# A change to a kernel

A Trainium2 kernel in raw Bass. Each change is traced through the code before it is run; then its result is given, and at the end why.

## The inputs

From the reference program:

~~~python
kernel_name = 'mk_flamingo_gated_d4_seqx_r8_1d4021'
~~~

The reference program's inputs, by name, type and shape:

~~~text
x: float32 [8, 256, 128]
ctx_1024: float32 [8, 256, 128]
mask_BxS2_if0: int32 [8, 256]
g_xattn: float32 [4]
g_ffn: float32 [4]
L0_ffn_ew: float32 [6, 3]
L0_ffn_act_w: float32 [6]
L0_ffn_We: float32 [20, 128, 128]
L0_ffn_be: float32 [20, 128]
L0_ffn_Wq: float32 [6, 128, 128]
L0_ffn_Wk: float32 [6, 128, 128]
L0_ffn_Wv: float32 [6, 128, 128]
L0_ffn_Wo: float32 [6, 128, 128]
L0_ffn_ln_g: float32 [128]
L0_ffn_ln_b: float32 [128]
L1_xattn_ln_gamma: float32 [128]
L1_xattn_ln_beta: float32 [128]
L1_xattn_w_q: float32 [128, 1024]
L1_xattn_w_kv: float32 [128, 2048]
L1_xattn_w_out: float32 [1024, 128]
L1_xattn_b_out: float32 [128]
L1_xattn_gate: float32 [1]
L1_ffn_clip_x: float32 [1]
L1_ffn_clip_down: float32 [1]
L1_ffn_w_gate: float32 [352, 128]
L1_ffn_w_up: float32 [352, 128]
L1_ffn_w_down: float32 [128, 352]
L2_xattn_W: float32 [128, 128]
L2_xattn_b: float32 [128]
L2_ffn_w1: float32 [512, 128]
L2_ffn_b1: float32 [512]
L2_ffn_w2: float32 [128, 512]
L2_ffn_b2: float32 [128]
L3_xattn_Wq: float32 [128, 128]
L3_xattn_bq: float32 [128]
L3_xattn_Wk: float32 [128, 128]
L3_xattn_bk: float32 [128]
L3_xattn_Wv: float32 [128, 128]
L3_xattn_bv: float32 [128]
L3_xattn_Wo: float32 [128, 128]
L3_xattn_bo: float32 [128]
L3_ffn_r1_w: float32 [64, 134]
L3_ffn_r1_b: float32 [64]
L3_ffn_r2_w: float32 [32, 64]
L3_ffn_w_up: float32 [32, 512, 128]
L3_ffn_w_down: float32 [32, 128, 256]
L3_ffn_a_up: float32 [16, 256, 128]
L3_ffn_a_down: float32 [16, 128, 128]
~~~

## The kernel

This version passes the check below. Parts that the changes do not touch are left out, as marked.

~~~python
from contextlib import ExitStack
import numpy as np
import concourse.bass as bass
from concourse import mybir
from concourse.alu_op_type import AluOpType as ALU
F32 = mybir.dt.float32
BF16 = mybir.dt.bfloat16
F32R = mybir.dt.float32r
U32 = mybir.dt.uint32
I32 = mybir.dt.int32
ACT = mybir.ActivationFunctionType
AX = mybir.AxisListType.X
RMAX = bass.bass_isa.ReduceOp.max
ds = bass.ds
P = 128
B, S, D = 8, 256, 128
NT = B * S // P
# ... lines 18 to 21 left out
class Flow:
# ... lines 23 to 34 left out
    def own(self, sem):
        n = self.name
        self.parts_in, self.kept = sem(n + "_parts_in"), sem(n + "_kept")
        self.stk_full, self.stk_hi, self.stk_done = sem(n + "_stk_full"), sem(n + "_stk_hi"), sem(n + "_stk_done")
        self.nmax_full, self.nmax_out = sem(n + "_nmax_full"), sem(n + "_nmax_out")
        self.top_in = [sem(n + "_top_in_first"), sem(n + "_top_in_second")]
        self.slots_in = [sem(f"{n}_slots_in_{k}") for k in range(self.ring)]
# ... lines 42 to 106 left out
def flamingo(nc, T, out):
    with ExitStack() as ctx:
        def sb(name, shape, dt=F32, scope=ctx):
            return scope.enter_context(nc.sbuf_tensor(name, shape, dt))
        sems = {}
        def sem(name):
            if name not in sems:
                sems[name] = ctx.enter_context(nc.semaphore(name))
            return sems[name]
        banks = ctx.enter_context(nc.psum_tensor("bank", [P, 8, 512], F32))
        bank = [banks[:, i, :] for i in range(8)]
        bank16 = [b.bitcast(BF16) for b in bank]
        ident = sb("ident", [P, P])
# ... lines 120 to 128 left out
        V = sb("V", [P, NT * 16 * 32])
# ... lines 130 to 163 left out
        stage_done = sem("stage_done")
        dma_in = sem("dma_in")
        dma_out = sem("dma_out")
        full = {"A": sem("full_act"), "D": sem("full_dve")}
        evac = {"A": sem("evac_act"), "D": sem("evac_dve")}
        ln_ask, ln_answer = sem("ln_ask"), sem("ln_answer")
        dve_chain, act_chain, pool_chain = sem("dve_chain"), sem("act_chain"), sem("pool_chain")
        sm_full, max_done = sem("sm_full"), sem("max_done")
        for L in attentions:
            L.own(sem)
        st_full, exp_done, pv_done, norm_done = sem("st_full"), sem("exp_done"), sem("pv_done"), sem("norm_done")
        ot_free, rt_full = sem("ot_free"), sem("rt_full")
        mean_ask, mean_full = sem("mean_ask"), sem("mean_full")
        class Seat:
# ... lines 178 to 187 left out
            def link(self, ins):
                self.links += 1
                ins.then_inc(self.chain, 1)
                self.eng.wait_ge(self.chain, self.links)
            def barrier(self):
                self.barriers += 1
                self.eng.drain().then_inc(stage_done, 1)
                self.eng.wait_ge(stage_done, 5 * self.barriers)
            def settle(self):
                for who in "AD":
                    if self.emptied[who]:
                        self.eng.wait_ge(evac[who], self.emptied[who])
            def follow(self):
                for who in "AD":
                    past = [c for w, c in self.uses[:-3] if w == who]
                    if past:
                        self.eng.wait_ge(evac[who], past[-1])
# ... lines 205 to 209 left out
            def fill(self, who):
                j = self.next_bank(who)
                if j >= 8:
                    w, c = self.uses[j - 8]
                    self.eng.wait_ge(evac[w], c)
                return j % 8
            def take(self, who, me):
                j = self.next_bank(who)
                if who != me:
                    return None
                self.eng.wait_ge(full[me], self.emptied[me])
                return j % 8
        def rstd_dve(v, var, n, eps, scale):
# ... lines 223 to 225 left out
            d.drain().then_inc(ln_ask, 1)
# ... lines 227 to 236 left out
        def bc(ap, shape):
            return ap.to_broadcast(shape)
# ... lines 239 to 265 left out
        t_full, t_done, u_full, u_done = sem("t_full"), sem("t_done"), sem("u_full"), sem("u_done")
        y_full, y_done = sem("y_full"), sem("y_done")
        wd_in, w_full, w_hi, w_done = sem("wd_in"), sem("w_full"), sem("w_hi"), sem("w_done")
# ... lines 269 to 299 left out
        def flow_pool(g, L, base):
            e = g.eng
            for kind, u, j in L.events():
# ... lines 303 to 320 left out
                elif kind == "S" and L.node:
# ... lines 322 to 326 left out
                    for k in range(2):
# ... lines 328 to 331 left out
                        e.tensor_tensor(lo, node, hi.bitcast(F32), ALU.subtract).then_inc(L.parts_in, 1)
        def flow_pe(p, L, base):
# ... lines 334 to 357 left out
            def mask_a(g):
                if g > Pb + 1:
                    pe.wait_ge(max_done, g - 1)
                for t in range(2):
                    o = t * S + t * P
                    for x in range(2):
                        pe.matmul(bank[L.first(g - Pb) + x][:, o:o + P], identb[:, :], cmask[:, 0, :], start=(t == 0), stop=False,
                                  skip_group_check=True)
            for kind, u, j in L.events():
# ... lines 367 to 369 left out
                if kind == "W":
                    b = turning(kind, u, j)
                    pe.wait_ge(wd_in, 2 * u + 2)
                    for k in range(3):
                        e_ = NODES[u][k][0]
                        w = wd[:, k, :] if k < 2 else Wn[:, 2, u, :]
                        pe.matmul(b[:, k * P:(k + 1) * P], WeT[:, e_, :], w, start=True, stop=True,
                                  skip_group_check=True)
                        last = pe.matmul(b[:, 3 * P + k:3 * P + k + 1], w, beT[:, e_:e_ + 1], start=True, stop=True,
                                         skip_group_check=True)
# ... lines 380 to 489 left out
        def flow_act(a, L, base):
            act = a.eng
            Pb, Ub = base["P"], base["U"]
            place = L.banks()
            for kind, u, j in L.events():
# ... lines 495 to 503 left out
                elif kind == "O":
                    act.wait_ge(pv_done, (Pb + L.pairs * u) // 2 + 2 * (j + 1))
                    act.copy(OT[:].rearrange("p k q -> p (k q)"), bank[4]).then_inc(ot_free, 1)
# ... lines 507 to 540 left out
        def flow_dve(v, L, base):
            d = v.eng
            Pb, Ub = base["P"], base["U"]
            place = L.banks()
            for kind, u, j in L.events():
                g = Pb + L.pairs * u + j
                c, n = u // B, u % B
                if kind == "A":
# ... lines 549 to 551 left out
                    A = banks[:, L.first(j):L.first(j) + 2, :]
# ... lines 553 to 576 left out
                elif kind == "R":
                    q = Ub + L.outs * u + j
                    d.wait_ge(rt_full, q + 1)
                    o = bank[place[kind, u, j]].rearrange("p (t x e) -> p t x e", t=2, e=32)
                    R = Rden[:, :, 0:8].unsqueeze(3)
# ... lines 582 to 586 left out
                    d.tensor_tensor(y.rearrange("p t (x d) -> p t x d", d=L.dh), o[:, :, :, 0:L.dh],
                                    bc(R, [P, 2, 8, L.dh]), ALU.mult).then_inc(norm_done, 1)
                elif kind == "W":
                    b = bank[place[kind, u, j]]
# ... lines 591 to 593 left out
                    for k in range(2):
                        d.scalar_tensor_tensor(out=wst[:, par, k, 1, :], in0=b[:, k * P:(k + 1) * P], scalar=e_[k],
                                               in1=wst[:, par, k, 0, :].bitcast(F32), op0=ALU.mult,
                                               op1=ALU.subtract)
# ... lines 598 to 603 left out
        def setup_sp(s):
            e = s.eng
            e.dma_start(X[:], x_rows).then_inc(dma_in, 16)
            e.dma_start(ident[:], T["c_ident"]).then_inc(dma_in, 16)
            e.dma_start(cmaskf[:], T["c_mask"].rearrange("a p k -> p a k")).then_inc(dma_in, 16)
            e.dma_start(bmean[:], T["c_bmean"]).then_inc(dma_in, 16)
            e.dma_start(gates[:, 0:4], T["g_xattn"].rearrange("(a n) -> a n", a=1).to_broadcast([P, 4])).then_inc(dma_in, 16)
            e.dma_start(gates[:, 4:8], T["g_ffn"].rearrange("(a n) -> a n", a=1).to_broadcast([P, 4])).then_inc(dma_in, 16)
# ... lines 612 to 617 left out
        def setup_dve(v):
            v.eng.wait_ge(dma_in, 16 * v.count("in", N_IN))
            v.link(v.eng.tensor_copy(identb[:], ident[:]))
# ... lines 621 to 628 left out
        def rotate(seat, src, dst, tmp):
            e = seat.eng
            for j in range(2):
# ... lines 632 to 635 left out
                c = bc(rope[:, 0, j, :].unsqueeze(1).unsqueeze(1), sh)
                s = bc(rope[:, 1, j, :].unsqueeze(1).unsqueeze(1), sh)
# ... lines 638 to 641 left out
                e.tensor_tensor(ye, t1, t2, ALU.subtract)
# ... lines 643 to 675 left out
        def l0x_dve(v):
# ... lines 677 to 684 left out
            v.link(d.tensor_tensor(xc, xs, bc(bank[0][:, 0:256].unsqueeze(2), sh), ALU.subtract))
# ... lines 686 to 690 left out
            v.link(d.tensor_tensor(xc, xc, bc(st3[:].unsqueeze(2), sh), ALU.mult))
# ... lines 692 to 715 left out
        def transposes_pe(p, src, who="ADAD"):
            for c, w in enumerate(who):
                p.follow()
                b = p.fill(w)
                for k in range(4):
                    last = p.eng.transpose(bank[b][:, k * P:(k + 1) * P], src(4 * c + k), ident[:, :])
                last.then_inc(full[w], 1)
        def cols_pe(p, weight, srcT, who="ADAD"):
            for c, w in enumerate(who):
                p.follow()
                b = p.fill(w)
                p.eng.matmul(bank[b][0:weight.shape[1], :], weight, srcT[:, c * 512:(c + 1) * 512],
                             start=True, stop=True).then_inc(full[w], 1)
        def rows_pe(p, srcT, weight, who="ADAD"):
            for c, w in enumerate(who):
                p.follow()
                b = p.fill(w)
                for k in range(4):
                    t = 4 * c + k
                    last = p.eng.matmul(bank[b][:, k * P:(k + 1) * P], srcT[:, t * P:(t + 1) * P], weight,
                                        start=True, stop=True, skip_group_check=True)
                last.then_inc(full[w], 1)
        def empty(seat, me, put, who="ADAD"):
            for c, w in enumerate(who):
                b = seat.take(w, me)
                if b is not None:
                    put(c, bank[b][:, :]).then_inc(evac[me], 1)
        def put_plain(seat, me, dst):
            def put(c, b):
                o = dst[:, c * 512:(c + 1) * 512]
                return seat.eng.copy(o, b) if me == "A" else seat.eng.tensor_copy(o, b)
# ... lines 747 to 754 left out
        def put_v(seat, me, L):
            def put(c, b):
                o = v_view(L)[:, 4 * c:4 * c + 4, :, 0:L.dh].rearrange("p t h d -> p (t h) d")
                i = b.rearrange("p (x d) -> p x d", d=L.dh)
                return seat.eng.copy(o, i) if me == "A" else seat.eng.tensor_copy(o, i)
# ... lines 760 to 762 left out
        s1 = ExitStack()
        nodes = sb("nodes", [P, 6, B * S], scope=s1)
        WeT = sb("WeT", [P, 20, D], scope=s1)
        spare = V[:, NT * 8 * 32 + 24 * D:NT * 16 * 32].rearrange("p (a c) -> p a c", c=D)
        WeS, lng = spare[:, 0:6], spare[:, 6:8]
# ... lines 768 to 787 left out
        def row_bc(name, n):
            return T[name].rearrange("(a n) -> a n", a=1).to_broadcast([P, n])
        def l0f_sp(s):
            e = s.eng
            loads = [(WeT[:], T["L0_WeT"]),
# ... lines 793 to 797 left out
                     (ew[:], T["L0_ffn_ew"].rearrange("(a c) k -> a (c k)", a=1).to_broadcast([P, 18])),
# ... lines 799 to 810 left out
        def l0f_pool(g):
# ... lines 812 to 815 left out
            for c in range(6):
                e.tensor_tensor(WeS[:, c], WeS[:, c], bc(ew[:, 3 * c:3 * c + 1], [P, D]), ALU.mult)
                g.link(e.tensor_tensor(Wn[:, 3, c], Wn[:, 3, c], bc(actw[:, c:c + 1], [P, D]), ALU.mult))
# ... lines 819 to 845 left out
        def l0f_dve(v):
# ... lines 847 to 861 left out
            v.link(d.tensor_tensor(Qf[:], Qf[:], bc(lng[:, 0].unsqueeze(1), sh_), ALU.mult))
            v.link(d.tensor_tensor(Qf[:], Qf[:], bc(lng[:, 1].unsqueeze(1), sh_), ALU.add))
# ... lines 864 to 868 left out
        s2 = ExitStack()
# ... lines 870 to 889 left out
        p_full, hi_done, lo_done = sem("p_full"), sem("hi_done"), sem("lo_done")
        vch_full, vch_free = sem("vch_full"), sem("vch_free")
        nm_in, nm_full, nm_free = sem("nm_in"), sem("nm_full"), sem("nm_free")
        l1_sm, l1_max, l1_st, l1_exp, l1_pv = sem("l1_sm"), sem("l1_max"), sem("l1_st"), sem("l1_exp"), sem("l1_pv")
        pair_done, key_sum = sem("pair_done"), sem("key_sum")
        eo_full, eo_copy, et_full, eo_free = sem("eo_full"), sem("eo_copy"), sem("et_full"), sem("eo_free")
        def order1():
            out = [("V", 0, 0), ("V", 0, 1), ("V", 1, 0), ("V", 1, 1)]
            for u in range(-1, UNITS):
                a, b = u + 1 < UNITS, u >= 0
                for j in range(4):
# ... lines 901 to 910 left out
                    if b and j >= 2:
                        out.append(("G", u, j - 2))
                    elif u >= 1 and j == 0:
                        out.append(("G", u - 1, 3))
                    if u >= 2 and u % 2 == 0 and j >= 2:
                        out.append(("E" if j == 2 else "T", u // 2 - 1, 0))
                if a:
                    out.append(("A", u + 1, 3))
                if b:
                    out += [("W", u, 3), ("G", u, 2)]
                if a:
                    out.append(("N", u + 1, 0))
            return out + [("G", UNITS - 1, 3), ("E", B - 1, 0), ("T", B - 1, 0)]
# ... lines 924 to 935 left out
        def l1x_pool(g):
            e = g.eng
            def eye(c):
                return bc(ident[:, c:c + 8].unsqueeze(2), [P, 8, P])
# ... lines 940 to 954 left out
        def l1x_pe(p):
# ... lines 956 to 960 left out
            for kind, u, j in order1():
                g = 4 * u + j
                b, r = u // 2, u % 2
                if kind == "P":
                    if g > 0:
                        pe.wait_ge(lo_done, g)
                    w = slice(((4 * r) + j) * P, ((4 * r) + j + 1) * P)
                    pe.matmul(bank[5][:, 0:S], w_q[:, w], xnT[:, b * S:(b + 1) * S],
                              start=True, stop=True, skip_group_check=True)
                    pe.matmul(bank[5][:, S:2 * S], w_kv[:, w], ctxA[:, b * S:(b + 1) * S],
                              start=True, stop=True, skip_group_check=True).then_inc(p_full, 1)
# ... lines 972 to 981 left out
                elif kind == "A":
# ... lines 983 to 985 left out
                    for t in range(2):
                        for x in range(2):
                            y = qk_hi[64 * x:64 * x + 64, r, j]
                            last = pe.matmul(bank[x][:, t * S:(t + 1) * S], y[:, t * P:(t + 1) * P], y[:, S:2 * S],
                                             start=(t == 0), stop=True, skip_group_check=True)
# ... lines 991 to 999 left out
                elif kind == "B":
# ... lines 1001 to 1005 left out
                    for t in range(2):
                        k = slice(S + t * P, S + (t + 1) * P)
                        for f in range(4):
                            for x in range(2):
                                rs = slice(64 * x, 64 * x + 64)
# ... lines 1011 to 1013 left out
                                last = pe.matmul(bank[2 + x][:, t * S:(t + 1) * S], w, m, start=(t == 0 and f == 0),
                                                 stop=(f == 3), skip_group_check=True)
                    last.then_inc(l1_st, 1)
                elif kind == "W":
# ... lines 1018 to 1023 left out
                    for k in range(2):
                        for x in range(2):
                            pe.matmul(y[64 * x:64 * x + 64, 0:S], Vr[:, u % 8, k, 2 * j + x, :],
                                      Pp[:, g % 4, x, k * S:(k + 1) * S], start=(k == 0), stop=(k == 1),
                                      skip_group_check=True)
                    pe.wait_ge(key_sum, g + 1)
                    for x in range(2):
                        last = pe.matmul(y[64 * x:64 * x + 64, S:2 * S], ones[:, 0:64], Psum[:, g % 2, x, :],
                                         start=True, stop=True, skip_group_check=True)
                    last.then_inc(l1_pv, 1)
                elif kind == "E":
# ... lines 1035 to 1037 left out
                    for c in range(8):
                        last = pe.matmul(bank[6][:, 0:S], w_out[:, c, :], AnT[:, u % 2, c, :], start=(c == 0),
                                         stop=(c == 7), skip_group_check=True)
                    last.then_inc(eo_full, 1)
                elif kind == "T":
                    pe.wait_ge(eo_copy, u + 1)
                    for t in range(2):
                        last = pe.transpose(bank[6][:, S + t * P:S + (t + 1) * P], outT[:, t * P:(t + 1) * P],
                                            ident[:, :])
                    last.then_inc(et_full, 1)
            p.barrier()
        def l1x_act(a):
# ... lines 1050 to 1056 left out
            for kind, u, j in order1():
                g = 4 * u + j
                if kind == "P":
                    act.wait_ge(p_full, g + 1)
                    act.copy(qk_hi[:, u % 2, j, :], bank[5]).then_inc(hi_done, 1)
                elif kind == "V":
                    act.wait_ge(vch_full, 2 * u + j + 1)
                    act.copy(Vr[:, u % 8, j].rearrange("p h d -> p (h d)"), bank[6]).then_inc(vch_free, 1)
# ... lines 1065 to 1070 left out
                elif kind == "E":
                    act.wait_ge(eo_full, u + 1)
                    act.copy(outT[:], bank[6][:, 0:S]).then_inc(eo_copy, 1)
            a.barrier()
        def l1x_dve(v):
# ... lines 1076 to 1083 left out
            v.link(d.tensor_tensor(X[:], X[:], bc(brow[:].unsqueeze(1), [P, NT, D]), ALU.add))
            for kind, u, j in order1():
# ... lines 1086 to 1088 left out
                if kind == "P":
                    d.wait_ge(hi_done, g + 1)
                    d.tensor_tensor(qk_lo[:, r, j, :], bank[5], qk_hi[:, r, j, :].bitcast(F32),
                                    ALU.subtract).then_inc(lo_done, 1)
                elif kind == "A":
# ... lines 1094 to 1097 left out
                    if j == 3:
# ... lines 1099 to 1101 left out
                        top = bc(m.unsqueeze(2), [P, 2, 2, 8])
                        d.tensor_scalar(NMr[:, :, :, 0:8], top, -1.0, None, ALU.mult).then_inc(nm_in, 1)
                        d.wait_ge(nm_in, 3 * u + 1)
                        for x in range(2):
                            d.scalar_tensor_tensor(out=NMr[:, :, x, 8:16], in0=m, scalar=-1.0, in1=NMr[:, :, x, 0:8],
                                                   op0=ALU.mult, op1=ALU.subtract).then_inc(nm_in, 1)
# ... lines 1108 to 1110 left out
                elif kind == "G":
# ... lines 1112 to 1132 left out
        s3 = ExitStack()
# ... lines 1134 to 1156 left out
        all_ask, all_done = sem("all_ask"), sem("all_done")
# ... lines 1158 to 1183 left out
        def round_clip(v, src, dst, tmp, lo, hi):
            d = v.eng
            v.link(d.tensor_scalar(tmp, src, ROUND, ROUND, ALU.add, ALU.subtract))
# ... lines 1187 to 1195 left out
        def everywhere(v, k):
            v.eng.drain().then_inc(all_ask, 1)
            v.eng.wait_ge(all_done, v.count("all"))
        def ffn_dve(v, Q):
# ... lines 1200 to 1202 left out
            top = {"apply_absolute_value": Q.gated}
# ... lines 1204 to 1206 left out
            v.link(d.tensor_reduce(top1[:, 0:1], flat(Qf), AX, ALU.max, **top))
# ... lines 1208 to 1219 left out
            v.link(d.tensor_tensor(W, W, bc(Iw.unsqueeze(2), [fb, 4 * nw, D]), ALU.mult))
# ... lines 1221 to 1227 left out
            if not Q.gated:
                v.link(d.reciprocal(iw1[:, 0], sw1[:, 0]))
                v.link(d.tensor_tensor(b1c[:], b1c[:], iw1[:, 0], ALU.mult))
                v.link(d.tensor_scalar(b1c[:], b1c[:], ROUND, ROUND, ALU.add, ALU.subtract))
# ... lines 1232 to 1235 left out
            for c in range(4):
                for k in range(4):
                    i = 4 * c + k
                    o = hT[0:fb, k, c * 512:(c + 1) * 512]
                    v.take("A", "D")
                    if Q.gated:
                        b = v.take("D", "D")
                        d.wait_ge(evac["A"], v.emptied["A"])
                        d.scalar_tensor_tensor(out=o, in0=bank[b][0:fb, :], scalar=sw1[0:fb, 1, k:k + 1],
                                               in1=gact[0:fb, i % 2, :], op0=ALU.mult,
                                               op1=ALU.mult).then_inc(evac["D"], 1)
                        d.wait_ge(evac["D"], v.emptied["D"])
                    else:
                        d.wait_ge(evac["A"], v.emptied["A"])
                    last = d.tensor_reduce(most[0:fb, i:i + 1], o, AX, ALU.max, **top)
# ... lines 1251 to 1256 left out
            if not Q.gated:
                v.link(d.reciprocal(sw2[:, 1:2], sw2[:, 0:1]))
                v.link(d.tensor_tensor(b2c[:], b2c[:], sw2[:, 1:2], ALU.mult))
                v.link(d.tensor_scalar(b2c[:], b2c[:], ROUND, ROUND, ALU.add, ALU.subtract))
                v.link(d.tensor_tensor(b2c[:], b2c[:], sw2[:, 0:1], ALU.mult))
                v.link(d.tensor_scalar(diag[:, 1], ident[:], b2c[:, 0:1], g, ALU.mult, ALU.mult))
            v.link(d.tensor_scalar(diag[:, 0], ident[:], sw2[:, 0:1], g, ALU.mult, ALU.mult))
# ... lines 1264 to 1272 left out
            if not Q.gated:
                v.link(d.tensor_tensor(X[:], X[:], bc(orow[:, 1].unsqueeze(1), [P, NT, D]), ALU.add))
            v.settle()
            def add_rows(c, b):
                t = O[:, 4 * c:4 * c + 4, :]
                v.link(d.tensor_tensor(t, b.rearrange("p (t c) -> p t c", c=D),
                                       bc(orow[:, 0].unsqueeze(1), [P, 4, D]), ALU.mult))
# ... lines 1280 to 1282 left out
        FFN_T = "ADAD"
        def ffn_put_t(seat, me, Q):
            fb = Q.fb
            cp = seat.eng.copy if me == "A" else seat.eng.tensor_copy
# ... lines 1287 to 1296 left out
        def ffn_pe(p, Q):
# ... lines 1298 to 1303 left out
            for c, w in enumerate(FFN_T):
                b = bank16[p.fill(w)]
# ... lines 1306 to 1315 left out
                last.then_inc(full[w], 1)
            p.settle()
            for c in range(4):
                for k in range(4):
                    for i, w in enumerate("AD" if Q.gated else "A"):
                        b = bank[p.fill(w)]
                        pe.matmul(b[0:fb, :], w1T[:, i, k, 0:fb], xqT[:, c * 512:(c + 1) * 512],
                                  start=True, stop=True).then_inc(full[w], 1)
            p.barrier()
            p.settle()
            b = bank[p.fill("D")]
            for i in range(1 if Q.gated else 2):
                last = pe.matmul(b[:, i * P:(i + 1) * P], ones[:, :], diag[:, i], start=True, stop=True,
                                 skip_group_check=True)
            if Q.gated:
                last = pe.matmul(b[:, P:2 * P], ones[:, :], diag[:, 0], start=True, stop=True,
                                 skip_group_check=True)
            last.then_inc(full["D"], 1)
            for c in range(4):
                b = bank[p.fill("D")]
                for t in range(4):
                    for k in range(4):
                        last = pe.matmul(b[:, t * P:(t + 1) * P], hq[0:fb, k, (4 * c + t) * P:(4 * c + t + 1) * P],
                                         w2T[0:fb, k, :], start=(k == 0), stop=(k == 3), skip_group_check=True)
                last.then_inc(full["D"], 1)
            p.barrier()
        def ffn_act(a, Q):
# ... lines 1343 to 1352 left out
            for c in range(4):
                for k in range(4):
                    i = 4 * c + k
                    b = a.take("A", "A")
                    if Q.gated:
                        if i >= 2:
                            act.wait_ge(evac["D"], a.emptied["D"] - 1)
                        act.activation(gact[0:fb, i % 2, :], bank[b][0:fb, :], ACT.Silu,
                                       scale=sw1[0:fb, 0, k:k + 1]).then_inc(evac["A"], 1)
                        a.take("D", "A")
                    else:
                        act.activation(hT[:, k, c * 512:(c + 1) * 512], bank[b][:, :], ACT.Relu,
                                       scale=sw1[:, 0, k:k + 1], bias=b1c[:, k:k + 1]).then_inc(evac["A"], 1)
            a.barrier()
            for _ in range(5):
                a.take("D", "A")
            a.barrier()
        def x_loads(k):
            if k == 2:
                return [(Kf[:], T["ctx_1024"].rearrange("b (t p) c -> p (b t) c", p=P)),
                        (wx[:, 3], T["L2_WT"]), (bx[:, 3], row_bc("L2_xattn_b", D)),
                        (padi[:], T["mask_BxS2_if0"].unsqueeze(0).to_broadcast([16, B, S])),
                        (L2.rowk[:], T["c_rows"])]
            return ([(ctxT[:], T["ctxT"])] + [(wx[:, i], T[f"L3_W{n}T"]) for i, n in enumerate("qkvo")]
                    + [(bx[:, i], row_bc(f"L3_xattn_b{n}", D)) for i, n in enumerate("qkvo")]
# ... lines 1378 to 1386 left out
        def x_pool(g, k):
            L = attentions[k]
            values_ones(g, L)
            if k == 3:
                g.eng.drain().then_inc(v_blank, 1)
            loaded(g, len(x_loads(k)))
            queries_blank(g, L)
            if k == 2:
                g.link(g.eng.tensor_copy(v_view(L)[:, :, :, 0:L.dh], Kf[:].rearrange("p t (h d) -> p t h d", d=L.dh)))
                g.link(g.eng.tensor_scalar(padr[:], padi[:], 1.0, MASKED, ALU.is_equal, ALU.mult))
# ... lines 1397 to 1428 left out
        ln_ready, v_blank = sem("ln_ready"), sem("v_blank")
        def x_dve(v, k):
# ... lines 1431 to 1434 left out
            if k == 3:
                d.drain().then_inc(ln_ready, 1)
                empty(v, "D", put_plain(v, "D", ocol))
                def biased(dst, i):
                    def put(c, b):
                        n = D // L.dh
                        if i == 2:
                            o = v_view(L)[:, 4 * c:4 * c + 4, :, 0:L.dh]
                            r = bx[:, i].rearrange("p (h d) -> p h d", d=L.dh).unsqueeze(1)
                            return d.tensor_tensor(o, b.rearrange("p (t h d) -> p t h d", t=4, d=L.dh),
                                                   bc(r, [P, 4, n, L.dh]), ALU.add)
                        return d.tensor_tensor(dst[:, 4 * c:4 * c + 4, :], b.rearrange("p (t c) -> p t c", t=4),
                                               bc(bx[:, i].unsqueeze(1), [P, 4, D]), ALU.add)
                    return put
                for i, dst in enumerate((Qf, Kf, V)):
# ... lines 1450 to 1454 left out
            v.link(d.tensor_tensor(X[:], X[:], bc(bx[:, 3].unsqueeze(1), [P, NT, D]), ALU.add))
# ... lines 1456 to 1465 left out
        E, G, CAP, HID = 32, 16, 80, 64
        assert CAP == int(1.25 * B * S / E)
        NTOK = B * S
        s5 = ExitStack()
        st = sb("st", [P, NT, 8], scope=s5)
        stT = sb("stT", [8, NTOK], scope=s5)
        xfT = sb("xfT", [P, NTOK], scope=s5)
        hr = Pt[0:HID, 0:4, :].rearrange("p i c -> p (i c)")
# ... lines 1474 to 1480 stand in the diff
        i8 = sb("i8", [P, NT, 8], U32, scope=s5)
        i2 = sb("i2", [P, 2, NT], scope=s5)
        col = sb("col", [P, 4, NT], scope=s5)
        XG = sb("XG", [P, NT, D + 2], scope=s5)
        vals = sb("vals", [E, 2, CAP], scope=s5)
        idx = sb("idx", [E, CAP], U32, scope=s5)
        slot = sb("slot", [CAP, 2, E], scope=s5)
        sloti = sb("sloti", [CAP, E], U32, scope=s5)
        RING = 8
        xg = sb("xg", [CAP, RING, D + 2], scope=s5)
        xeT = sb("xeT", [P, 2, CAP], scope=s5)
        sil = sb("sil", [P, 2, 3, CAP], scope=s5)
        he = sb("he", [P, 2, 3, CAP], scope=s5)
# ... lines 1494 to 1505 stand in the diff
        m_up_full, m_sil, m_h = sem("m_up_full"), sem("m_sil"), sem("m_h")
        m_y_full, m_rows = sem("m_y_full"), sem("m_rows")
        m_w = [sem(f"m_weights{i}") for i in range(NW)]
        m_g = [sem(f"m_gathered{i}") for i in range(RING)]
# ... lines 1510 to 1515 stand in the diff
            return V[:, 1920 * i:1920 * (i + 1)] if i < WV else Wg[:, i - WV, :]
# ... lines 1517 to 1523 stand in the diff
            for dst, src in moe_loads():
                e.dma_start(dst, src).then_inc(dma_in, 16)
            s.count("in", 6)
            for y in ("s_y_even", "s_y_odd"):
                e.dma_start(T[y][0:2 * NTOK].rearrange("(p r) c -> p (r c)", p=P),
                            T["c_zero"].to_broadcast([P, 2 * NTOK * D // P])).then_inc(m_zero, 16)
            for i in range(5):
                e.dma_start(weights(i), T["L3_experts"][i]).then_inc(m_w[i], 16)
# ... lines 1532 to 1546 stand in the diff
                for b, y in enumerate(("s_y_even", "s_y_odd")):
                    e.dma_start(Yl[:, 4 * c:4 * c + 4, b],
                                T[y][1024 * c:1024 * (c + 1)].rearrange("(t p a) c -> p t a c", p=P, a=2)
                                ).then_inc(m_fin[c], 16)
            for c in range(4):
                e.wait_ge(m_x, c + 1)
                e.dma_start(out.rearrange("b (t p) c -> p (b t) c", p=P)[:, 4 * c:4 * c + 4],
                            X[:, 4 * c:4 * c + 4]).then_inc(dma_out, 16)
            s.count("out", 4)
            s.barrier()
        def moe_pool(g):
            e = g.eng
            g.count("in", 6)
# ... lines 1560 to 1565 stand in the diff
            for k in range(RING):
                gather(k)
            for k in range(E):
                e.wait_ge(m_rows, 2 * k + 2)
                if k >= 2:
                    e.wait_ge(m_put[(k - 2) % 4], 16 * ((k - 2) // 4 + 1))
                e.indirect_dma_start(out=T["s_y_odd" if k % 2 else "s_y_even"],
                                     out_offset=bass.IndirectOffsetOnAxis(ap=dsti[:, k % 4:k % 4 + 1], axis=0),
                                     in_=ye[:, k % 4, :], in_offset=None).then_inc(m_put[k % 4], 16)
                if k + RING < E:
                    gather(k + RING)
            g.barrier()
        def moe_pe(p):
# ... lines 1579 to 1582 left out
            for c, w in enumerate("ADAD"):
                b = bank[p.fill(w)]
                for k in range(4):
                    last = pe.transpose(b[0:7, k * P:(k + 1) * P], st[:, 4 * c + k, 0:7], ident[:, :])
                last.then_inc(full[w], 1)
            p.settle()
            for c in range(4):
                b = bank[p.fill("A")]
                o = slice(c * 512, (c + 1) * 512)
                pe.matmul(b[0:HID, :], r1[:, :], xfT[:, o], start=True, stop=False)
                pe.matmul(b[0:HID, :], r1s[0:7, :], stT[0:7, o], start=False, stop=True).then_inc(full["A"], 1)
            p.settle()
            b = bank[p.fill("D")]
            for t in range(NT):
                last = pe.matmul(b[:, t * E:(t + 1) * E], hr[:, t * P:(t + 1) * P], r2[:, :], start=True,
# ... lines 1598 to 1608 stand in the diff
                last = pe.transpose(b[0:CAP, k * E:(k + 1) * E], vals[:, k, :], ident[0:E, 0:E])
            last.then_inc(full["D"], 1)
            for k in range(3):
                pe.matmul(bank[k], ident[:, :], xfT[:, 512 * k:512 * k + 512], start=True, stop=True)
            p.settle()
            p.barrier()
            def turn(e):
                pe.wait_ge(m_g[e % RING], 16 * (e // RING) + 16)
                if e >= 1:
                    pe.wait_ge(m_xt_free, e)
                pe.transpose(bank[4][:, 0:CAP], xg[:, e % RING, 0:D], ident[0:CAP, 0:CAP]).then_inc(m_xt_full, 1)
            def up(e):
                q, g = e % 2, e // 2
                w = weights(g)
                pe.wait_ge(m_w[g % NW], 16 * (g // NW) + 16)
# ... lines 1624 to 1626 left out
                for k in range(6):
                    o = q * 512 + k * P if k < 2 else 1536 if k == 2 else q * 512 + (k - 1) * P if k < 5 else 1664
                    last = pe.matmul(bank[5 + q][:, k * CAP:(k + 1) * CAP], w[:, o:o + P], xeT[:, q, :], start=True,
                                     stop=True, skip_group_check=True)
                last.then_inc(m_up_full, 1)
            def down(e):
                q = e % 2
                w = weights(e // 2)
# ... lines 1635 to 1637 left out
                for k in range(3):
                    o = 1024 + q * 256 + k * P if k < 2 else 1792
                    last = pe.matmul(bank[2 + q][0:CAP, 0:D], he[:, q, k, :], w[:, o:o + P], start=(k == 0),
                                     stop=(k == 2))
                last.then_inc(m_y_full, 1)
# ... lines 1643 to 1645 left out
            for e in range(E):
                if e + 2 < E:
                    turn(e + 2)
                if e + 1 < E:
# ... lines 1650 to 1652 left out
        def moe_act(a):
# ... lines 1654 to 1660 left out
            for c, w in enumerate("ADAD"):
                b = a.take(w, "A")
                if b is not None:
                    act.copy(stT[0:7, c * 512:(c + 1) * 512], bank[b][0:7, :]).then_inc(evac["A"], 1)
            for c in range(4):
                b = a.take("A", "A")
                act.activation(hr[:, c * 512:(c + 1) * 512], bank[b][0:HID, :], ACT.Gelu).then_inc(evac["A"], 1)
            a.take("D", "A")
# ... lines 1669 to 1678 stand in the diff
            def across(e):
                act.wait_ge(m_xt_full, e + 1)
# ... lines 1681 to 1686 stand in the diff
                    across(e + 1)
                act.wait_ge(m_up_full, e + 1)
                if e >= 2:
# ... lines 1690 to 1695 stand in the diff
            ln_dve(v, X, Qf, 1e-5)
            v.link(d.memset(st[:], 1.0))
            m, var = moments(v, Qf)
            v.link(d.tensor_scalar(st[:, :, 0], m, 0.5, None, ALU.mult))
            v.link(d.tensor_scalar(col[:, 2], var, float(D) / (D - 1), None, ALU.mult))
            v.link(d.tensor_tensor(col[:, 3], st[:, :, 0], st[:, :, 0], ALU.mult))
            v.link(d.tensor_tensor(col[:, 3], col[:, 3], var, ALU.add))
            v.link(d.tensor_scalar(col[:, 3], col[:, 3], float(D), None, ALU.mult))
            d.drain().then_inc(ln_ask, 1)
# ... lines 1705 to 1707 left out
            v.link(d.scalar_tensor_tensor(out=O[:], in0=Qf[:], scalar=-1e-6, in1=O[:], op0=ALU.is_gt, op1=ALU.mult))
# ... lines 1709 to 1722 left out
            for c, w in enumerate("ADAD"):
                b = v.take(w, "D")
                if b is not None:
                    d.tensor_copy(stT[0:7, c * 512:(c + 1) * 512], bank[b][0:7, :]).then_inc(evac["D"], 1)
            for c in range(4):
                v.take("A", "D")
            b = v.take("D", "D")
            lg = bank[b][:, :].rearrange("p (t e) -> p t e", e=E)
            she = [P, NT, E]
            m = col[:, 0]
            v.link(d.tensor_reduce(m, lg, AX, ALU.max))
            d.tensor_tensor(pr[:], lg, bc(m.unsqueeze(2), she), ALU.subtract).then_inc(evac["D"], 1)
            v.settle()
            d.drain().then_inc(ln_ask, 1)
            d.wait_ge(ln_answer, v.count("ln"))
            v.link(d.tensor_reduce(m, pr[:], AX, ALU.add))
            v.link(d.reciprocal(m, m))
            v.link(d.tensor_tensor(pr[:], pr[:], bc(m.unsqueeze(2), she), ALU.mult))
            for t in range(NT):
                last = d.max(t8[:, t, :], pr[:, t, :])
            v.link(last)
            for t in range(NT):
                last = d.max_index(i8[:, t, :], t8[:, t, :], pr[:, t, :])
# ... lines 1746 to 1752 stand in the diff
            v.link(d.tensor_tensor(pr[:], pr[:], hit[:, 0], ALU.mult))
            v.link(d.scalar_tensor_tensor(out=hit[:, 0], in0=hit[:, 0], scalar=-1.0, in1=pr[:],
                                          op0=ALU.add, op1=ALU.add))
            v.link(d.tensor_tensor(m.unsqueeze(2), t8[:, :, 0:1], t8[:, :, 1:2], ALU.add))
            v.link(d.reciprocal(XG[:, :, D:D + 1], m.unsqueeze(2)))
# ... lines 1758 to 1788 stand in the diff
                if e >= 2:
                    d.wait_ge(m_y_full, e - 1)
                b = bank[5 + q][:, 3 * CAP:6 * CAP].rearrange("p (k s) -> p k s", k=3)
                d.tensor_tensor(he[:, q, 0:2], sil[:, q, 0:2], b[:, 0:2], ALU.mult).then_inc(m_h, 1)
                d.scalar_tensor_tensor(out=he[:, q, 2], in0=sil[:, q, 2], scalar=0.05, in1=b[:, 2],
                                       op0=ALU.mult, op1=ALU.mult).then_inc(m_h, 1)
            def back(e):
                u, x = e % 4, e % RING
# ... lines 1797 to 1802 stand in the diff
                d.tensor_scalar(ye[:, u, :], bank[2 + e % 2][0:CAP, 0:D], xg[:, x, D:D + 1], slot[:, 0, e:e + 1],
                                ALU.mult, ALU.mult).then_inc(m_rows, 1)
            front(0)
            for e in range(E):
# ... lines 1807 to 1812 stand in the diff
                d.wait_ge(m_fin[c], 32)
                two = Yl[:, 4 * c:4 * c + 4]
                v.link(d.tensor_tensor(two[:, :, 0], two[:, :, 0], two[:, :, 1], ALU.add))
                v.link(d.tensor_tensor(y, two[:, :, 0, 0], two[:, :, 0, 1], ALU.add))
                d.scalar_tensor_tensor(out=x, in0=y, scalar=g, in1=x, op0=ALU.mult, op1=ALU.add).then_inc(m_x, 1)
            v.barrier()
        def finish_sp(s):
            s.eng.wait_ge(dma_out, 16 * s.count("out", 0))
# ... lines 1821 to 1888 left out
def constants():
# ... lines 1890 to 1897 left out
    return {"c_rows": rows, "c_zero": np.zeros((1, 2 * B * S * D // P), np.float32), "c_iota": np.arange(B * S, dtype=np.float32)[None, :], "c_ident": np.eye(P, dtype=np.float32), "c_mask": mask, "c_bmean": bmean, "c_rope": rope}
def kernel(**inputs):
# ... lines 1900 to 1921 left out
    laid["L3_experts"] = _np.ascontiguousarray(
        _np.concatenate([up_, down_, laid["L3_ffn_a_up"].transpose(0, 2, 1), laid["L3_ffn_a_down"].transpose(0, 2, 1)], 2))
    laid.update(constants())
    arrays, T = {}, {}
    for name, a in laid.items():
        arrays[f"in_{name}"] = a
        T[name] = nc.dram_tensor(f"in_{name}", a.shape, _mybir.dt.from_np(a.dtype), kind="ExternalInput").ap()
    T["s_heads"] = nc.dram_tensor("s_heads", (B, 16, S, 8), F32, kind="Internal").ap()
# ... lines 1930 to 1935 stand in the diff
    return r.results[0]["x_out"]
~~~

## The check

Each version is built for the chip and then run in the instruction-level simulator with its race detector on. The run must end, and the outputs must be finite and agree with the reference within bounds. A version can fail by a data race, a semaphore race, a deadlock, NaN or inf, wrong values, a read of memory that it has not written, or a refusal by the build. The simulator fills memory that was never written with NaN and refuses most reads of bytes that still belong to an earlier tile. The race detector takes semaphore waits and drains, with what follows from them, as order. Queue order serves between TensorE's matmuls and transposes, except in the row-tile case below; on another engine it does not order a compute instruction's write after an earlier compute instruction's read, whatever the distance. It also counts as data races, when nothing orders them, two engines on one PSUM bank and 32-partition quadrant, reads included; two matmuls from different row tiles of one tiling mode into one bank and quadrant; and two Pool instructions in which different Q7 cores both read or both write the same 16 partitions, the cores being counted from each operand's start partition. A wait on an engine's compute instruction covers its earlier compute instructions. Most reads of SBUF or PSUM bytes last written under another tensor's name are refused, padding included.

## Change 1, to the kernel above

~~~diff
--- before.py
+++ after.py
@@ -1474,7 +1474,7 @@
         r1 = sb("r1", [P, HID], scope=s5)
         r1s = sb("r1s", [8, HID], scope=s5)
         r2 = sb("r2", [HID, E], scope=s5)
-        iotaE = sb("iotaE", [P, E], scope=s5)
+        iotaE = sb("iotaE", [P, 4 * CAP + 1], scope=s5)
         pr = sb("pr", [P, NT, E], scope=s5)
         hit = sb("hit", [P, 2, NT, E], scope=s5)
         t8 = sb("t8", [P, NT, 8], scope=s5)
@@ -1494,12 +1494,18 @@
         ye = sb("ye", [CAP, 4, D], scope=s5)
         dsti = sb("dsti", [CAP, 4], U32, scope=s5)
         rowS = sb("rowS", [CAP, E], scope=s5)
-        live = sb("live", [CAP, E], scope=s5)
+        spare = sb("spare", [CAP, E], scope=s5)
+        best = sb("best", [P, CAP], scope=s5)
+        besti = sb("besti", [P, CAP], U32, scope=s5)
+        token = sb("token", [P, CAP], scope=s5)
+        cand = sb("cand", [E, 2, 4 * CAP], scope=s5)
+        tokB = sb("tokB", [CAP, 8, 4 * CAP], scope=s5)
+        same = sb("same", [CAP, 4, 4 * CAP], scope=s5)
+        found = sb("found", [CAP, E], scope=s5)
         dump = sb("dump", [CAP, 1], scope=s5)
         NW, WV = 9, 4
         Wg = sb("Wg", [P, NW - WV, 1920], scope=s5)
-        with ExitStack() as s6:
-            sc = sb("sc", [E, 2, NTOK], scope=s6)
+        sc = sb("sc", [P, 2, 512], scope=s5)
         Yl = V[:].rearrange("p (t a b c) -> p t a b c", t=NT, a=2, b=2)
         s5.close()
         m_xt_full, m_xt_free = sem("m_xt_full"), sem("m_xt_free")
@@ -1510,6 +1516,9 @@
         m_put = [sem(f"m_put{i}") for i in range(4)]
         m_fin = [sem(f"m_final{i}") for i in range(4)]
         m_zero, m_x = sem("m_zero"), sem("m_x")
+        m_best, m_cand, m_token = sem("m_best"), sem("m_cand"), sem("m_token")
+        m_tok = [sem(f"m_tokens{i}") for i in range(8)]
+        m_same, m_found, m_index, m_row = sem("m_same"), sem("m_found"), sem("m_index"), sem("m_row")
         xg_out = sem("xg_out")
         def weights(g):
             i = g % NW
@@ -1517,7 +1526,7 @@
         def moe_loads():
             return [(r1[:], T["L3_r1T"][0:D]), (r1s[0:6], T["L3_r1T"][D:D + 6]),
                     (r1s[6:7], T["L3_ffn_r1_b"].rearrange("(a n) -> a n", a=1)), (r2[:], T["L3_r2T"]),
-                    (iotaE[:], T["c_iota"][:, 0:E].to_broadcast([P, E])),
+                    (iotaE[:], T["c_iota"][:, 0:4 * CAP + 1].to_broadcast([P, 4 * CAP + 1])),
                     (dump[:], T["c_iota"][:, 0:CAP].rearrange("a n -> n a"))]
         def moe_sp(s):
             e = s.eng
@@ -1532,15 +1541,30 @@
             s.barrier()
             s.barrier()
             e.dma_start(T["s_rows"].rearrange("(t p) c -> p t c", p=P), XG[:]).then_inc(xg_out, 16)
+            e.wait_ge(xg_out, 16)
+            e.wait_ge(m_best, 1)
+            for c in range(4):
+                e.dma_start(cand[:, 0, CAP * c:CAP * c + CAP], best[32 * c:32 * c + 32]).then_inc(m_cand, 16)
+            e.wait_ge(m_best, 2)
+            for c in range(4):
+                e.dma_start(T["s_cand"][:, CAP * c:CAP * c + CAP], token[32 * c:32 * c + 32]).then_inc(m_token, 16)
+            e.wait_ge(m_token, 64)
+            def tokens(k):
+                e.dma_start(tokB[:, k % 8], T["s_cand"][k:k + 1].to_broadcast([CAP, 4 * CAP])).then_inc(m_tok[k % 8], 16)
+            for k in range(8):
+                tokens(k)
             for i in range(5, NW):
                 e.dma_start(weights(i), T["L3_experts"][i]).then_inc(m_w[i], 16)
-            e.wait_ge(xg_out, 16)
             e.wait_ge(m_zero, 32)
             s.barrier()
             s.barrier()
-            for i in range(NW, G):
-                e.wait_ge(m_y_full, 2 * (i - NW + 1))
-                e.dma_start(weights(i), T["L3_experts"][i]).then_inc(m_w[i % NW], 16)
+            for k in range(8, E):
+                e.wait_ge(m_same, k - 7)
+                tokens(k)
+                if k >= 14 and k % 2 == 0 and k // 2 - 7 < G - NW:
+                    i = k // 2 - 7 + NW
+                    e.wait_ge(m_y_full, 2 * (i - NW + 1))
+                    e.dma_start(weights(i), T["L3_experts"][i]).then_inc(m_w[i % NW], 16)
             for u in range(4):
                 e.wait_ge(m_put[u], 16 * (E // 4))
             for c in range(4):
@@ -1560,6 +1584,7 @@
             for _ in range(4):
                 g.barrier()
             def gather(k):
+                e.wait_ge(m_index, k + 1)
                 e.indirect_dma_start(out=xg[:, k % RING, :], out_offset=None, in_=T["s_rows"],
                                      in_offset=bass.IndirectOffsetOnAxis(ap=sloti[:, k:k + 1], axis=0)
                                      ).then_inc(m_g[k % RING], 16)
@@ -1598,11 +1623,12 @@
                                  stop=True, skip_group_check=True)
             last.then_inc(full["D"], 1)
             p.barrier()
-            for c, w in enumerate("ADAD"):
-                b = bank[p.fill(w)]
+            b = bank[p.fill("D")]
+            for c in range(4):
                 for k in range(4):
-                    last = pe.transpose(b[0:E, k * P:(k + 1) * P], hit[:, 0, 4 * c + k, :], ident[:, :])
-                last.then_inc(full[w], 1)
+                    last = pe.matmul(b[E * c:E * c + E, k * P:(k + 1) * P], hit[:, 0, 4 * c + k, :], ident[:, :],
+                                     start=True, stop=True, skip_group_check=True)
+            last.then_inc(full["D"], 1)
             p.barrier()
             b = bank[p.fill("D")]
             for k in range(2):
@@ -1669,10 +1695,7 @@
             act.wait_ge(ln_ask, a.count("ln"))
             act.activation(pr[:], pr[:], ACT.Exp).then_inc(ln_answer, 1)
             a.barrier()
-            for c, w in enumerate("ADAD"):
-                b = a.take(w, "A")
-                if b is not None:
-                    act.copy(sc[:, 0, c * 512:(c + 1) * 512], bank[b][0:E, :]).then_inc(evac["A"], 1)
+            a.take("D", "A")
             a.barrier()
             a.take("D", "A")
             a.barrier()
@@ -1681,6 +1704,11 @@
                 if e >= 2:
                     act.wait_ge(m_up_full, e - 1)
                 act.copy(xeT[:, e % 2, :], bank[4][:, 0:CAP]).then_inc(m_xt_free, 1)
+            def find(e):
+                act.wait_ge(m_same, e + 1)
+                act.activation(same[:, e % 4], same[:, e % 4], ACT.Copy, accum_out=found[:, e:e + 1]).then_inc(m_found, 1)
+            for e in range(RING):
+                find(e)
             across(0)
             for e in range(E):
                 if e + 1 < E:
@@ -1690,6 +1718,8 @@
                     act.wait_ge(m_h, 2 * e - 2)
                 act.activation(sil[:, e % 2], bank[5 + e % 2][:, 0:3 * CAP].rearrange("p (k s) -> p k s", k=3),
                                ACT.Silu).then_inc(m_sil, 1)
+                if e + RING < E:
+                    find(e + RING)
             a.barrier()
         def moe_dve(v):
             d = v.eng
@@ -1746,7 +1776,7 @@
             v.link(last)
             v.link(d.tensor_copy(i2[:], i8[:, :, 0:2].rearrange("p t a -> p a t")))
             for k in range(2):
-                last = d.tensor_tensor(hit[:, k], bc(iotaE[:].unsqueeze(1), she),
+                last = d.tensor_tensor(hit[:, k], bc(iotaE[:, 0:E].unsqueeze(1), she),
                                        bc(i2[:, k].unsqueeze(2), she), ALU.is_equal)
             v.link(last)
             v.link(d.tensor_tensor(hit[:, 0], hit[:, 0], hit[:, 1], ALU.add))
@@ -1758,31 +1788,56 @@
             d.tensor_copy(XG[:, :, D + 1:D + 2], i2[:, 0].unsqueeze(2))
             v.link(d.tensor_copy(XG[:, :, 0:D], Qf[:]))
             v.barrier()
-            for c, w in enumerate("ADAD"):
-                b = v.take(w, "D")
-                if b is not None:
-                    d.tensor_copy(sc[:, 0, c * 512:(c + 1) * 512], bank[b][0:E, :]).then_inc(evac["D"], 1)
+            b = v.take("D", "D")
+            d.tensor_copy(sc[:, 0], bank[b][:, :]).then_inc(evac["D"], 1)
             v.settle()
-            for k in range(CAP // 8):
-                o = slice(8 * k, 8 * k + 8)
-                a_, b_ = sc[:, k % 2, :], sc[:, 1 - k % 2, :]
-                v.link(d.max(vals[:, 0, o], a_))
-                v.link(d.max_index(idx[:, o], vals[:, 0, o], a_))
-                if k < CAP // 8 - 1:
-                    v.link(d.match_replace(b_, vals[:, 0, o], a_, -3.0e38))
+            def top(values, places, lists):
+                for k in range(CAP // 8):
+                    o = slice(8 * k, 8 * k + 8)
+                    a_, b_ = lists[:, k % 2, :], lists[:, 1 - k % 2, :]
+                    v.link(d.max(values[:, o], a_))
+                    last = d.max_index(places[:, o], values[:, o], a_)
+                    if k < CAP // 8 - 1:
+                        last = d.match_replace(b_, values[:, o], a_, -3.0e38)
+                    v.link(last)
+            top(best, besti, sc)
+            d.drain().then_inc(m_best, 1)
+            v.link(d.tensor_copy(token[:], besti[:]))
+            for c in range(1, 4):
+                o = slice(E * c, E * c + E)
+                last = d.tensor_scalar(token[o], token[o], 512.0 * c, None, ALU.add)
+            v.link(last)
+            d.drain().then_inc(m_best, 1)
+            d.wait_ge(m_cand, 64)
+            top(vals[:, 0], idx, cand)
             v.link(d.tensor_scalar(vals[:, 0], vals[:, 0], 0.0, None, ALU.max))
+            v.link(d.tensor_scalar(cand[:, 0, 0:CAP], vals[:, 0], 0.0, None, ALU.is_gt))
             v.link(d.tensor_copy(vals[:, 1], idx[:]))
+            v.link(d.scalar_tensor_tensor(out=vals[:, 1], in0=vals[:, 1], scalar=1.0, in1=cand[:, 0, 0:CAP], op0=ALU.add,
+                                          op1=ALU.mult))
             v.barrier()
             b = v.take("D", "D")
             v.link(d.tensor_copy(slot[:], bank[b][0:CAP, 0:2 * E].rearrange("p (a e) -> p a e", a=2)))
-            d.tensor_copy(sloti[:], slot[:, 1]).then_inc(evac["D"], 1)
             v.link(d.tensor_scalar(dump[:], dump[:], 2.0, float(2 * NTOK), ALU.mult, ALU.add))
-            d.tensor_scalar(live[:], slot[:, 0], 0.0, None, ALU.is_gt)
-            v.link(d.tensor_scalar(rowS[:], slot[:, 1], 2.0, dump[:], ALU.mult, ALU.subtract))
-            v.link(d.tensor_tensor(rowS[:], rowS[:], live[:], ALU.mult))
-            v.link(d.tensor_scalar(rowS[:], rowS[:], dump[:], None, ALU.add))
+            d.tensor_scalar(spare[:], slot[:, 0], 0.0, dump[:], ALU.is_le, ALU.mult).then_inc(evac["D"], 1)
             v.settle()
             v.barrier()
+            def look(e):
+                d.wait_ge(m_tok[e % 8], 16 * (e // 8) + 16)
+                if e >= 4:
+                    d.wait_ge(m_found, e - 3)
+                d.scalar_tensor_tensor(out=same[:, e % 4], in0=iotaE[0:CAP, 1:4 * CAP + 1], scalar=slot[:, 1, e:e + 1],
+                                       in1=tokB[:, e % 8], op0=ALU.is_equal, op1=ALU.mult).then_inc(m_same, 1)
+            def place(e):
+                d.wait_ge(m_found, e + 1)
+                d.tensor_copy(sloti[:, e:e + 1], found[:, e:e + 1]).then_inc(m_index, 1)
+                d.scalar_tensor_tensor(out=rowS[:, e:e + 1], in0=found[:, e:e + 1], scalar=2.0, in1=spare[:, e:e + 1],
+                                       op0=ALU.mult, op1=ALU.add).then_inc(m_row, 1)
+            look(0)
+            look(1)
+            for e in range(RING):
+                look(e + 2)
+                place(e)
             def front(e):
                 q = e % 2
                 d.wait_ge(m_sil, e + 1)
@@ -1797,6 +1852,7 @@
                 d.wait_ge(m_g[x], 16 * (e // RING) + 16)
                 if e >= 4:
                     d.wait_ge(m_put[u], 16 * (e // 4))
+                d.wait_ge(m_row, e + 1)
                 d.scalar_tensor_tensor(out=dsti[:, u:u + 1], in0=xg[:, x, D + 1:D + 2], scalar=iotaE[0:CAP, e:e + 1],
                                        in1=rowS[:, e:e + 1], op0=ALU.not_equal, op1=ALU.add).then_inc(m_rows, 1)
                 d.wait_ge(m_y_full, e + 1)
@@ -1807,6 +1863,10 @@
                 if e + 1 < E:
                     front(e + 1)
                 back(e)
+                if e + RING < E:
+                    if e + RING + 2 < E:
+                        look(e + RING + 2)
+                    place(e + RING)
             g = gates[:, 7:8]
             for c in range(4):
                 x, y = X[:, 4 * c:4 * c + 4], O[:, 4 * c:4 * c + 4]
@@ -1930,6 +1990,7 @@
     T["s_rows"] = nc.dram_tensor("s_rows", (B * S, D + 2), F32, kind="Internal").ap()
     for y in ("s_y_even", "s_y_odd"):
         T[y] = nc.dram_tensor(y, (2 * B * S + 2 * 80, D), F32, kind="Internal").ap()
+    T["s_cand"] = nc.dram_tensor("s_cand", (32, 4 * 80), F32, kind="Internal").ap()
     out = nc.dram_tensor("x_out", (B, S, D), F32, kind="ExternalOutput").ap()
     flamingo(nc, T, out)
     r = _run(nc, [arrays], core_ids=[0])
~~~

### Trace

1. The hunks, in order.
 - `iotaE` grows from 32 to 321 columns.
 - `live` becomes `spare`. `best`, `besti`, `token`, `cand`, `tokB`, `same` and `found` are new. `sc` goes from [32,2,2048] in s6 to [128,2,512] in s5.
 - There are new semaphores, and `iotaE` gets a wider load.
 - SP: candidate copies, `s_cand` writes, token broadcasts, and weight loads merged into the token loop.
 - Pool: `gather` waits on `m_index`.
 - PE: four transposing fills become one fill of 16 matmuls at partitions 32c.
 - ACT: one take instead of four, and `find`.
 - DVE: two-level top-80, `spare`, `look`, `place`, a wait on `m_row`.
 - A DRAM tensor `s_cand` [32,320].

2. PE scores. `pe.matmul(b[E * c:E * c + E, k * P:(k + 1) * P], hit[:, 0, 4 * c + k, :], ident[:, :], ...)` has K=128, M=32, N=128, with output at partitions 0, 32, 64 and 96 of one bank. All are fp32. Columns 0-511 of all four quadrants get written. Does `start=True` destroy a neighbour? The Trainium skill (PSUM) says it clears bits over bank × written quadrant and leaves data alone, and nothing here accumulates. All use the full row range, so there are no different row tiles. Closed.

3. Fill and take counts. PE does `fill("D")` once; ACT `a.take("D", "A")` once; DVE `v.take("D", "D")` once, with one `evac["D"]` increment on the copy to `sc`. The second stage keeps one D on each. Counts agree.

4. Bank rotation. The number of fills before the `vals` transposes drops from four plus one to one plus one, so that bank moves back by three modulo 8. Right after, PE runs `for k in range(3): pe.matmul(bank[k], ident[:, :], ...)` before `p.settle()`, while DVE may still read `bank[b][0:CAP, 0:2 * E]`. Is the new b one of 0, 1, 2?
 The ffn counts are 4+32+5=41 gated and 4+16+5=25 otherwise. If one of each, or any two, ran before, the sum is 2 modulo 4. The helpers printed use four fills each, and the router adds 4+4+1. On that count the old b was 2+9+4=15, that is 3 modulo 4: bank 3 or 7, both clear of 0-2. The new b is then 0 modulo 4: bank 0 or 4. Bank 4 is clean; bank 0 would be a PE write beside an unordered DVE read.
 Lines 205-209, 1579-1582 and the earlier PE stages, which decide between them, are left out. This stays open.

5. First top-80. `top(best, besti, sc)` runs k=0..9. At k=0 it reads list 0 and `match_replace` writes list 1; at k=1 it writes list 0, last read by k=0's `max_index`. That read precedes the linked `match_replace`, and a wait covers earlier instructions. At k=9, `last` is `max_index`, linked. `sc[:, 0]` is complete through `v.settle()`. Closed.

6. Candidate copies. `d.drain().then_inc(m_best, 1)` orders `best`; four DMAs bring `m_cand` to 64, and DVE waits for the full 64. `cand[e,0,80c+j]` is `best[32c+e,j]`. `token` is the index plus 512c, on partitions 32, 64 and 96 by three linked tensor_scalars, then a drain takes `m_best` to 2. `s_cand[e,80c+j]` is `token[32c+e,j]`, the same order. SP waits `m_token` 64 before any read of `s_cand`, and all 32×320 elements are written. `cand[:,1]` is written by `match_replace` before k=1 reads it. Closed.

7. Values. Can 80 per quarter lose a winner? The global top 80 lie within the four quarter top 80s, so no. `vals[:, 1]` is (idx+1)·live, from 0 to 320. `look` compares it with `iotaE[0:CAP, 1:4 * CAP + 1]`, values 1..320, and multiplies by the token id; the sum is the token for a live slot, and 0 for a dead one. `spare` is dump where score ≤ 0, else 0, so `rowS` = 2·token live, and dump dead. The removed formula gave the same. `dump` is linked before its use as a scalar; `spare` carries `evac` and `v.settle()` follows. Dead slots gather row 0, which is legal. Closed.

8. tokB ring. `tokens(0..7)` go to fresh slots. For k=8, `m_same` ≥ 1 means look(0) is done; k=31 needs 24, look(23). `m_tok[e % 8]` is awaited at 16·(e//8)+16, and a slot's second DMA starts only after its first was awaited. One DMA per semaphore is in flight. Closed.

9. `same` ring. look(4) waits `m_found` 1, find(0); look(31) waits 28, find(27). ACT rewrites `same` in place after `m_same` e+1. `found` has a column per expert, and `place` waits `m_found` e+1. The operands of `Copy` with `accum_out` are SBUF fp32, which ScalarE accepts. `gather(k)` waits `m_index` k+1; `back` waits `m_row` e+1. Closed.

10. Deadlock? Before the loop DVE issues look 0..9 and place 0..7; ACT issues find 0..7, which need only those. In a middle trip e=5, DVE runs front(6), back(5), look(15), place(13). look(15) needs tokens(15), which sits behind SP's wait for `m_y_full` 2 at k=14; back(5) already waited for 6. In general tokens(k+1) sits behind k-12, and look(k+1) follows back(k-9), which waited k-8. place(13) needs find(13), which ACT runs after silu(5), with look(13) issued in trip 3. Pool's gather(13) follows put 5 and place(13). Last additions: e=21 gives look(31), e=23 gives place(31) and find(31). No cycle.

11. Weights. k=14,16,...,26 give i=9..15, seven loads, each with the old wait 2(i-8). For i=15, the token wait is `m_same` 19, look(18), trip 8; its use is up(30). Closed.

12. Barriers. SP keeps its four; `m_best`, `m_cand` and `m_token` are all met before the third, since DVE waits on SP's copies and SP waits only on drains DVE has already issued. The `xg_out` wait moved earlier still precedes it. Closed.

13. Space. New bytes per partition: 1156+320·3+2560+10240+5120+128+4096=24260, less the old `sc` of 16384: about 7,900 more at that scope's peak. The other tensors are partly left out, so a total cannot be formed. The name `spare` rebinds an earlier view of V; the printed uses (`WeS`, `lng`) are evaluated where they stand, and no printed closure reads it.

14. Weighing. No printed line shows a certain failure. The one live risk is step 4: a shift of three banks that could put the `vals` transposes in bank 0 under the unguarded matmuls, which would be a data race. It rests on a count that is left out. The riskiest new access that closes is the reuse of `same`, by `d.wait_ge(m_found, e - 3)`. The forecast is a pass, with a data race as the main alternative.

Verdict before the run: it passes the check (chance of passing: 60 in 100).

### Result

The version passed the check. It also gave the right result on a Trainium2 chip.

## Why change 1 passed

A near version deadlocked:

~~~text
DeadlockException: Deadlock detected!
simulate(): machine quiescent with 11 timeline(s) still parked — deadlock:
  Core 0: ACT waits for DVE, DVE waits for ACT.
  Core 0: ACT is stuck at I-22432 (Activation, kernel.py:1709): m_same (Sem249) is 9 and must be >= 10. DVE I-6736 (TensorScalarPtr, kernel.py:1829) would add 1, but comes 6 instructions after I-6727, where DVE is stuck; 22 more instructions would add to it.
  Core 0: DVE is stuck at I-6727 (TensorTensor, kernel.py:1846): m_sil (Sem207) is 1 and must be >= 2. ACT I-22437 (Activation, kernel.py:1719) would add 1, but comes 3 instructions after I-22432, where ACT is stuck; 30 more instructions would add to it.
[cut]
~~~

From that version to this one (the hunks that bear on the fault; 3 others are left out):

~~~diff
--- before.py
+++ after.py
@@ -1707,6 +1707,6 @@
             def find(e):
                 act.wait_ge(m_same, e + 1)
-                act.activation(same[:, e % 2], same[:, e % 2], ACT.Copy, accum_out=found[:, e:e + 1]).then_inc(m_found, 1)
-            for e in range(RING + 1):
+                act.activation(same[:, e % 4], same[:, e % 4], ACT.Copy, accum_out=found[:, e:e + 1]).then_inc(m_found, 1)
+            for e in range(RING):
                 find(e)
             across(0)
@@ -1719,6 +1719,6 @@
                 act.activation(sil[:, e % 2], bank[5 + e % 2][:, 0:3 * CAP].rearrange("p (k s) -> p k s", k=3),
                                ACT.Silu).then_inc(m_sil, 1)
-                if e + RING + 1 < E:
-                    find(e + RING + 1)
+                if e + RING < E:
+                    find(e + RING)
             a.barrier()
         def moe_dve(v):
@@ -1835,6 +1835,7 @@
                                        op0=ALU.mult, op1=ALU.add).then_inc(m_row, 1)
             look(0)
+            look(1)
             for e in range(RING):
-                look(e + 1)
+                look(e + 2)
                 place(e)
             def front(e):
@@ -1864,6 +1865,6 @@
                 back(e)
                 if e + RING < E:
-                    if e + RING + 1 < E:
-                        look(e + RING + 1)
+                    if e + RING + 2 < E:
+                        look(e + RING + 2)
                     place(e + RING)
             g = gates[:, 7:8]
~~~

The easiest place to break is the loop between ACT and DVE. DVE trip e runs `front(e + 1)`, which waits for `m_sil` e+2, before its new `look`. ACT runs `find` after silu(e), so silu(e+1) stands behind that `find`.

In the near version the prologue issued look 0..8 (`m_same` 9) and find 0..8. In trip 0 ACT ran `find(e + RING + 1)`, that is find(9), which needs `m_same` 10. Only look(9) adds that, and it stood after front(1), which needs silu(1). The message shows this cycle: `m_same` is 9 and must be 10, `m_sil` is 1 and must be 2. The 22 further adders are look 10..31.

Now look 0..9 precede the loop, and trip e's find(e+8) needs only look(e+8). For e≥2 that comes from `look(e + RING + 2)` in trip e-2, behind front(e-1), whose silu(e-1) ACT has already issued. By the code, either the earlier `find` or the further `look` alone would break the cycle (not run). The four `same` slots give slack and are not needed for that.

The deciding rule comes from the code and the message: an in-order queue must not wait for an increment that stands behind its own later work.

The trace in hindsight. The forecast was right. Step 10 decided it: "with look(13) issued in trip 3" is the true closing line, though it never names front(6)'s wait for silu(6), the kind of edge that deadlocked the near version, there at front(1). Step 14 named step 4's bank as the one live risk, and the `same` ring as the riskiest access that closes.

Step 5 is false at "last read by k=0's max_index": k=0's `match_replace` reads list 0 after it, as `a_`; it is linked, so the closing holds. Step 6 is inexact at "three linked tensor_scalars": only the last of the three is linked, and that wait covers the other two. Step 12 is false at "SP keeps its four": `moe_sp` prints five barriers, four of them before the token loop.

Step 4's bank count rested on left-out lines and a guess; the checked run reported no such conflict, so likely no unordered overlap with banks 0-2. Step 13 left the space total open; the build settles it.

To carry over. When work for a later item is moved into a loop shared by two in-order engines, write each engine's order for trips 0 and e, and check that no wait's increment stands behind a wait of the other engine that needs this one's own later work.
